# Graph convolution, selective scan and mixture-of-experts block over 2048 rows

A Trainium2 kernel in raw Bass, and a series of changes to it. Each change is traced through the code, then its result is given.

The 2048 rows are handled as four chunks of 512; `phase` gives the pieces between the opening and the closing a time, so that one chunk's scan runs beside the former chunk's expert layer and the next chunk's projections. `program` turns this into a head, a loop body and a tail, and each engine plays its own pieces in that order. TensorE fills PSUM banks, of which `SPARE` is shared by several kinds of piece and counted by `spare_read`; ScalarE evacuates and applies table functions, VectorE runs the scans and expert products, and GpSimd prepares rows and gates. SBUF buffers are reused under other names: `low` and `rest` lie in `xh`, and `ln1p` is `xth`. Ordering between engines is by counting semaphores, most of whose thresholds are computed from the chunk number, and dependent instructions of one engine are mostly ordered in the same way.

## The inputs

The reference program's inputs, by name, type and shape:

~~~text
x: float32 [2048, 128]
adj: float32 [2048, 2048]
L0_gnn_gcn_w: float32 [128, 128]
L0_gnn_gcn_b: float32 [128]
L0_gnn_ln_g: float32 [128]
L0_gnn_ln_b: float32 [128]
L0_gnn_w_in: float32 [128, 512]
L0_gnn_conv_w: float32 [256, 4]
L0_gnn_conv_b: float32 [256]
L0_gnn_w_xp: float32 [256, 40]
L0_gnn_w_dt: float32 [8, 256]
L0_gnn_b_dt: float32 [256]
L0_gnn_A_log: float32 [256, 16]
L0_gnn_D_skip: float32 [256]
L0_gnn_w_out: float32 [256, 128]
L0_ffn_router_w: float32 [8, 128]
L0_ffn_w1: float32 [8, 341, 128]
L0_ffn_w2: float32 [8, 128, 341]
L0_ffn_w3: float32 [8, 341, 128]
~~~

## The kernel

This version passes the check below. Parts that the changes do not touch are left out, as marked.

~~~python
from contextlib import ExitStack
import concourse.bass as bass
from concourse import mybir
F32 = mybir.dt.float32
BF16 = mybir.dt.bfloat16
U32 = mybir.dt.uint32
ALU = mybir.AluOpType
ACT = mybir.ActivationFunctionType
P = 128
L = 2048
D = 128
DI = 256
HALVES = DI // P
NS = 16
RANK = 8
TAPS = 4
E = 8
HID = 341
EPS = 1e-5
T = 512
CHUNKS = L // T
J = T // P
JT = L // P
PIECE = 4
PIECES = JT // PIECE
HT = [128, 128, HID - 256]
STEPS = E * len(HT)
BC0 = 32
PRE = TAPS - 1
OWN_ALONE = (2, 4, 6, 8, 10, 12, 13, 14, 15)
OWN_BESIDE = (13, 14, 15)
def first(k):
    return isinstance(k, int) and k == 0
def last(k):
    return isinstance(k, int) and k == CHUNKS - 1
def own_states(k):
    return OWN_ALONE if first(k) else OWN_BESIDE
def shared(n_own):
    return NS - n_own - 1
def adds_before(k):
    return 0 if first(k) else shared(len(OWN_ALONE)) + (k - 1) * shared(len(OWN_BESIDE))
def own_before(k):
    return 0 if first(k) else len(OWN_ALONE) + 1 + (k - 1) * (len(OWN_BESIDE) + 1)
SPARE_USERS = ("graph_g", "graph_turn", "x", "z", "xp", "dt", "gate_x")
AFTER = {"u": ("x", 1), "graph_rows": ("graph_g", 0)}
STATE_PIECES = {"decay": -4, "row_b": -4, "drive": -4, "row_c": 1, "scan": 5, "weigh": 10, "keep": 15, "add": 25}
BESIDE = {
    "skip": (15,), "z": (30, 40), "w_out": (0,), "norm": (6,), "x_turn": (10,), "route": (20,),
    "x": (60, 70), "u": (86,), "xp": (90,), "dt": (100, 106), "soft": (120, 126),
    "gated": tuple(21 + 12 * e for e in range(E)), "gate_x": tuple(26 + 13 * e for e in range(E)), "ffn_open": (31,),
    "step": tuple(35 + s * 4.7 for s in range(STEPS)), "ffn_close": (146,), "ffn_out": (151,),
}
ALONE = {
    "skip": (15,), "z": (30, 40),
    "x": (70, 80), "u": (96,), "xp": (100,), "dt": (110, 116), "soft": (130, 136),
}
STAGE_A = {
    1: {"graph_z": (0,), "graph_g": (3,), "graph_rows": (6,), "graph_norm": (16,), "graph_turn": (18,)},
    2: {"graph": (17, 27, 37, 47), "graph_z": (51,), "graph_g": (54,), "graph_rows": (56,), "graph_norm": (66,), "graph_turn": (68,)},
    3: {"graph": (67, 77, 87, 97), "graph_z": (101,), "graph_g": (104,), "graph_rows": (106,), "graph_norm": (116,), "graph_turn": (118,)},
}
SHIFT = {"pe": {}, "act": {}, "dve": {}, "pool": {}}
OF_FORMER = ("w_out", "norm", "x_turn", "route", "gated", "gate_x", "ffn_open", "step", "ffn_close", "ffn_out")
OF_THIS = ("skip", "z")
def opening():
    kinds = [("graph", 0, 0), ("graph", 1, 0), ("graph", 2, 0), ("graph", 3, 0), ("graph_z", 0, 0), ("graph_g", 0, 0),
             ("graph", 0, 1), ("graph", 1, 1), ("graph_rows", 0, 0), ("graph_norm", 0, 0), ("graph_turn", 0, 0),
             ("x", 0, 0), ("x", 1, 0), ("graph", 2, 1), ("u", 0, 0), ("xp", 0, 0), ("graph", 3, 1), ("dt", 0, 0), ("dt", 1, 0),
             ("soft", 0, 0), ("soft", 1, 0), ("turn_over", 0, 0), ("decay", 0, 0), ("row_b", 0, 0), ("drive", 0, 0)]
    return kinds
def closing(c):
    kinds = [("w_out", 0), ("norm", 0), ("x_turn", 0), ("route", 0), ("gated", 0), ("gated", 1), ("gate_x", 0), ("ffn_open", 0)]
    for s in range(STEPS):
        e = s // len(HT) + 1
        if s % len(HT) == 0 and e < E:
            if e + 1 < E:
                kinds.append(("gated", e + 1))
            kinds.append(("gate_x", e))
        kinds.append(("step", s))
    return [(what, i, c) for what, i in kinds + [("ffn_close", 0), ("ffn_out", 0)]]
def phase(engine, k, c, m):
    timed = []
    for what, at in STATE_PIECES.items():
        for i in range(NS):
            if 10 * i + at < 0:
                if m is not None:
                    timed.append((153, what, i, m))
            else:
                timed.append((10 * i + at, what, i, k))
    if m is not None:
        timed.append((151, "turn_over", 0, m))
    timed.append((170, "gate_y", 0, k))
    for what, times in (ALONE if c is None else BESIDE).items():
        chunk = c if what in OF_FORMER else k if what in OF_THIS else m
        if chunk is not None:
            timed += [(at, what, i, chunk) for i, at in enumerate(times)]
    if c is None:
# ... lines 98 to 101 left out
def numbered(order, spare_order, before):
    held = {piece: n for n, piece in enumerate(piece for piece in spare_order if piece[0] in SPARE_USERS)}
    out = []
    for what, i, chunk in order:
        if what in SPARE_USERS:
            n = held[what, i, chunk]
        elif what == "step":
            n = held["gate_x", i // len(HT), chunk] + 1
        elif what in AFTER:
            n = held[AFTER[what] + (chunk,)] + 1
        else:
            n = 0
        out.append((what, i, chunk, before + n))
    return out
def spares(order):
    return sum(piece[0] in SPARE_USERS for piece in order)
def program(engine):
    head = {e: opening() + phase(e, 0, None, 1) for e in ("pe", engine)}
    body = {e: phase(e, "k", "c", "m") for e in ("pe", engine)}
    tail = {e: phase(e, CHUNKS - 1, CHUNKS - 2, None) + closing(CHUNKS - 1) for e in ("pe", engine)}
    per_head, per_body = spares(head["pe"]), spares(body["pe"])
    def loop(c):
        chunk = {"c": c, "k": c + 1, "m": c + 2}
        return [(what, i, chunk[role], held + per_body * c) for what, i, role, held in numbered(body[engine], body["pe"], per_head)]
    return (numbered(head[engine], head["pe"], 0), loop,
            numbered(tail[engine], tail["pe"], per_head + per_body * (CHUNKS - 2)))
def build_kernel(nc, A, out):
    with ExitStack() as ctx:
        def sb(name, shape, dt=F32):
            return ctx.enter_context(nc.sbuf_tensor(name, shape, dt))
        def sem(name):
            return ctx.enter_context(nc.semaphore(name))
        def bank(name):
            return ctx.enter_context(nc.psum_tensor(name, [P, T], F32))
# ... lines 136 to 139 left out
        xn2 = sb("xn2", [P, J, D])
        gated = sb("gated", [P, 2, J, D])
        gx = sb("gx", [P, 4, T])
        th = sb("th", [P, 4, T])
# ... lines 144 to 187 left out
        def x_t(k):
            return h_t[:, bass.ds(k * T, T)]
# ... lines 190 to 200 left out
        ln1p = xth
        low = xh
        rest = xh[:, 0, :]
        stack_next = sb("stack_next", [P, T], BF16)
        dt_ = sb("dt_", [P, HALVES, T])
        dtu = sb("dtu", [P, HALVES, T])
        decay = sb("decay", [P, 2, HALVES, T])
        drive = sb("drive", [P, 2, HALVES, T])
        hs = sb("hs", [P, 2, HALVES, T])
        state = sb("state", [P, NS, HALVES])
# ... lines 211 to 234 left out
        C_ROW = bank("C_ROW")
        B_ROW = bank("B_ROW")
        SPARE = bank("SPARE")
        H1 = [bank(f"H1_{i}") for i in range(2)]
        H3 = [bank(f"H3_{i}") for i in range(2)]
        OUT = bank("OUT")
# ... lines 241 to 258 left out
        dve_mvg = sem("dve_mvg")
        pool_r1 = sem("pool_r1")
        dve_xn1 = sem("dve_xn1")
        dve_ffn_w = sem("dve_ffn_w")
        dve_c = sem("dve_c")
        dve_halved = sem("dve_halved")
        pool_c2 = sem("pool_c2")
        act_c = sem("act_c")
        pool_c = sem("pool_c")
        pe_x = sem("pe_x")
        pe_z = sem("pe_z")
        spare_read = sem("spare_read")
        act_xth = sem("act_xth")
        act_zth = sem("act_zth")
        dve_u = sem("dve_u")
        pool_stack = sem("pool_stack")
        pool_sz = sem("pool_sz")
        pe_xp = sem("pe_xp")
        pe_dt = sem("pe_dt")
        act_pre = sem("act_pre")
        act_ew = sem("act_ew")
        act_low = sem("act_low")
        act_ln = sem("act_ln")
        dve_dt = sem("dve_dt")
        dve_dtu = sem("dve_dtu")
        pe_B = sem("pe_B")
        pe_C = sem("pe_C")
        act_B = sem("act_B")
        act_keep = sem("act_keep")
        act_skip = sem("act_skip")
        dve_stack = sem("dve_stack")
        act_decay = sem("act_decay")
        pool_drive = sem("pool_drive")
        dve_scan = sem("dve_scan")
        dve_prod = sem("dve_prod")
        pool_y = sem("pool_y")
        dve_yg = sem("dve_yg")
        pe_wo = sem("pe_wo")
        dve_x2 = sem("dve_x2")
        dve_mv2 = sem("dve_mv2")
        pool_r2 = sem("pool_r2")
        dve_xn2 = sem("dve_xn2")
        pe_xt = sem("pe_xt")
# ... lines 302 to 316 left out
        pe_w2 = sem("pe_w2")
        act_out = sem("act_out")
        def over(ap, shape):
            return ap.broadcast_to(shape)
# ... lines 321 to 335 left out
        ] + [
            (w_dt[:], A["w_dt"]), (w_out[:], A["w_out"].rearrange("(h p) m -> p h m", p=P)),
            (router[:], A["router"]),
        ]
# ... lines 340 to 344 left out
        def _(sp):
            def load_x(q):
                rows = slice(q * PIECE, (q + 1) * PIECE)
                sp.dma_start(xn[:, rows, :], A["x"][:, rows, :]).then_inc(ld_x[q], 16)
            def load_piece(i):
                k, q = divmod(i, PIECES)
                if i >= 2:
                    sp.wait_ge(pe_adj, i - 1)
                sp.dma_start(adj_sb[:, i % 2], A["adj"][k, :, q * PIECE:(q + 1) * PIECE, :]).then_inc(ld_adj[i % 2], 16)
            def load_res(k):
                if not first(k):
                    sp.wait_ge(dve_x2, k)
                sp.dma_start(x_res[:], A["x"][:, bass.ds(k * J, J), :]).then_inc(ld_res, 16)
            def store(k):
                sp.wait_ge(act_out, k + 1)
                sp.dma_start(out[:, bass.ds(k * T, T)], out_sb[:]).then_inc(out_dma, 16)
            load_x(0)
# ... lines 362 to 387 left out
        def _(pe):
            head, loop, tail = program("pe")
            def piece(what, i, k, held):
                if what in SPARE_USERS and not (isinstance(held, int) and held == 0):
                    pe.wait_ge(spare_read, held)
                if what == "graph":
                    if i == 0 and not first(k):
                        pe.wait_ge(act_z, k)
                    if first(k):
                        pe.wait_ge(dve_xn1, i + 1)
                    pe.wait_ge(ld_adj[i % 2], 16 * ((k * PIECES + i) // 2 + 1))
# ... lines 399 to 402 left out
                elif what == "graph_g":
                    if first(k):
                        pe.wait_ge(ld_cst, 16 * len(small_loads))
                    pe.wait_ge(act_z, k + 1)
# ... lines 407 to 414 left out
                elif what == "x":
                    if first(k) and i == 0:
                        pe.wait_ge(ld_w, 16 * len(w_loads))
                        pe.wait_ge(dve_prep, 1)
# ... lines 419 to 422 left out
                elif what == "z":
                    pe.matmul(SPARE[:], w_in[:, DI + i * P:DI + (i + 1) * P], h_t[:, bass.ds(k * T + PRE, T)],
                              start=True, stop=True).then_inc(pe_z, 1)
                elif what == "xp":
                    pe.wait_ge(dve_u, k + 1)
                    for h in range(HALVES):
                        mm = pe.matmul(SPARE[:], w_xp[:, h, :], u[:, h, :], start=(h == 0), stop=(h == HALVES - 1))
                    mm.then_inc(pe_xp, 1)
                elif what == "dt":
                    pe.matmul(SPARE[:], w_dt[:, i * P:(i + 1) * P], xps[0:RANK, :], start=True, stop=True).then_inc(pe_dt, 1)
                elif what == "row_b":
                    if i == 0:
                        pe.wait_ge(dve_stack, k + 1)
                    if not first(k) or i >= 1:
                        pe.wait_ge(act_B, k * NS + i)
                    pe.matmul(B_ROW[:], over(pick[:, i:i + 1], [P, P]), stack[:], start=True, stop=True).then_inc(pe_B, 1)
                elif what == "row_c":
                    if not first(k) or i >= 1:
                        pe.wait_ge(dve_prod, k * NS + i)
                    pe.matmul(C_ROW[:], over(pick[:, NS + i:NS + i + 1], [P, P]), stack[:], start=True, stop=True).then_inc(pe_C, 1)
                elif what == "w_out":
                    pe.wait_ge(dve_yg, k + 1)
                    for j in range(J):
                        for h in range(HALVES):
                            mm = pe.matmul(H1[1][:, j * P:(j + 1) * P], yg[:, h, j * P:(j + 1) * P], w_out[:, h, :],
                                           start=(h == 0), stop=(h == HALVES - 1))
                    mm.then_inc(pe_wo, 1)
                elif what == "x_turn":
                    pe.wait_ge(dve_xn2, k + 1)
                    for j in range(J):
                        mm = pe.transpose(H3[0][:, j * P:(j + 1) * P], xn2[:, j, :], ident[:])
                    mm.then_inc(pe_xt, 1)
                elif what == "route":
                    pe.wait_ge(act_now, k + 1)
                    for j in range(J):
                        mm = pe.matmul(H3[1][:, j * E:(j + 1) * E], x_now[:, j * P:(j + 1) * P], router[:], start=True, stop=True)
                    mm.then_inc(pe_rt, 1)
                elif what == "gate_x":
                    pe.wait_ge(pool_gated, k * E + i + 1)
                    for j in range(J):
                        mm = pe.transpose(SPARE[:, j * P:(j + 1) * P], gated[:, i % 2, j, :], ident[:])
                    mm.then_inc(pe_gt, 1)
                elif what == "ffn_open":
                    pe.wait_ge(act_z, CHUNKS)
                    pe.wait_ge(dve_x2, k + 1)
                    pe.wait_ge(act_xt, k + 1)
                    for j in range(J):
                        mm = pe.matmul(OUT[:, j * P:(j + 1) * P], x2[:, j, :], ident[:], start=(j == 0), stop=False,
                                       skip_group_check=True)
                    mm.then_inc(pe_x2, 1)
                    pe.wait_ge(dve_lg, k + 1)
                elif what == "step":
                    e, m = divmod(i, len(HT))
                    M = HT[m]
                    col = e * HID + m * P
                    if i >= 2:
                        pe.wait_ge(dve_a1, k * STEPS + i - 1)
                    pe.matmul(H1[i % 2][0:M, :], w1[:, col:col + M], x_t(k), start=True, stop=True).then_inc(pe_h1, 1)
                    if m == 0:
                        pe.wait_ge(spare_read, held)
                    if i >= 2:
                        pe.wait_ge(dve_hid, k * STEPS + i - 1)
                    pe.matmul(H3[i % 2][0:M, :], w3[:, col:col + M], gx[:, e % 4, :], start=True, stop=True).then_inc(pe_h3, 1)
                    if i >= 2:
                        down(i - 2, k)
                elif what == "ffn_close":
                    down(STEPS - 2, k)
                    down(STEPS - 1, k)
            def down(i, c):
                e, m = divmod(i, len(HT))
                pe.wait_ge(dve_hid, c * STEPS + i + 1)
                pe.matmul(OUT[:], w2[0:HT[m], m, e, :], hid[0:HT[m], i % 3, :], start=False, stop=(i == STEPS - 1),
                          skip_group_check=True).then_inc(pe_w2, 1)
# ... lines 496 to 505 left out
        def _(act):
            head, loop, tail = program("act")
            def piece(what, i, k, held):
                if what == "graph_z":
                    act.wait_ge(pe_adj, PIECES * (k + 1))
                    if not first(k):
                        act.wait_ge(pe_g, k)
                    act.copy(z_sb[:], OUT[:]).then_inc(act_z, 1)
                elif what == "graph_g":
                    act.wait_ge(pe_g, k + 1)
                    if not first(k):
                        act.wait_ge(pe_ht, k)
                    act.copy(g_pre[:], SPARE[:].rearrange("p (j c) -> p j c", j=J)).then_inc(spare_read, 1)
                elif what == "graph_turn":
                    act.wait_ge(pe_ht, k + 1)
                    act.activation(h_t[:, bass.ds(PRE + k * T, T)], SPARE[:], ACT.Identity, scale=ln_g[:], bias=ln_b[:])\
                       .then_inc(spare_read, 1)
                elif what == "x":
                    if first(k):
                        act.wait_ge(dve_prep, 1)
                    act.wait_ge(pe_x, 2 * k + i + 1)
                    act.activation(xh[:, i, :], SPARE[:], ACT.Identity, bias=conv_bh[:, i:i + 1]).then_inc(spare_read, 1)
                elif what == "u":
                    act.wait_ge(spare_read, held)
                    act.activation(xth[:], xh[:], ACT.Tanh).then_inc(act_xth, 1)
                elif what == "z":
                    act.wait_ge(pe_z, 2 * k + i + 1)
                    act.copy(zh[:, i, :], SPARE[:]).then_inc(spare_read, 1)
                    if i == HALVES - 1:
                        act.wait_ge(spare_read, held + 1)
                        act.activation(zth[:], zh[:], ACT.Tanh).then_inc(act_zth, 1)
                elif what == "xp":
                    act.wait_ge(pe_xp, k + 1)
                    act.copy(xps[:], SPARE[:]).then_inc(spare_read, 1)
                elif what == "dt":
                    if i == 0 and not first(k):
                        act.wait_ge(pool_sz, k)
                    act.wait_ge(pe_dt, 2 * k + i + 1)
                    act.activation(pre[:, i, :], SPARE[:], ACT.Identity, bias=b_dt[:, i:i + 1]).then_inc(spare_read, 1)
                    if i == HALVES - 1:
                        act.wait_ge(spare_read, held + 1)
                        act.activation(ab[:], pre[:], ACT.Abs).then_inc(act_c, 1)
                        act.wait_ge(act_c, k + 1)
                        act.activation(ew[:], ab[:], ACT.Exp, scale=-1.0).then_inc(act_ew, 1)
                        act.wait_ge(act_ew, k + 1)
                        act.wait_ge(pool_stack, k + 1)
                        act.activation(low[:], ew[:], ACT.Identity, bias=1.0).then_inc(act_low, 1)
                        act.wait_ge(act_low, k + 1)
                        act.activation(ln1p[:], low[:], ACT.Ln).then_inc(act_ln, 1)
                elif what == "decay":
                    if i == 0:
                        act.wait_ge(dve_dt, k + 1)
                    if not first(k) or i >= 2:
                        act.wait_ge(dve_scan, 2 * (k * NS + i - 1))
                    for h in range(HALVES):
                        act.activation(decay[:, i % 2, h, :], dt_[:, h, :], ACT.Exp, scale=a_neg[:, h, i:i + 1]).then_inc(act_decay, 1)
                elif what == "row_b":
                    act.wait_ge(pe_B, k * NS + i + 1)
                    if not first(k) or i >= 2:
                        act.wait_ge(pool_drive, k * NS + i - 1)
                    act.copy(b_row[:, i % 2, :], B_ROW[:]).then_inc(act_B, 1)
                elif what == "keep":
                    act.wait_ge(dve_scan, 2 * (k * NS + i + 1))
                    act.copy(state[:, i, :], hs[:, i % 2, :, T - 1]).then_inc(act_keep, 1)
                elif what == "skip":
                    if not first(k):
                        act.wait_ge(dve_yg, k)
                    for h in range(HALVES):
                        act.activation(yown[:, h, :], u[:, h, :], ACT.Identity, scale=d_skip[:, h:h + 1]).then_inc(act_skip, 1)
                elif what == "x_turn":
                    act.wait_ge(pe_xt, k + 1)
                    act.copy(x_now[:], H3[0][:]).then_inc(act_now, 1)
                    act.copy(x_t(k), H3[0][:]).then_inc(act_xt, 1)
                elif what == "route":
                    act.wait_ge(dve_td, k + 1)
                    act.activation(top_e[:], top_d[:], ACT.Exp).then_inc(act_te, 1)
                elif what == "gate_x":
                    act.wait_ge(pe_gt, k * E + i + 1)
                    if i >= 4:
                        act.wait_ge(pe_h3, k * STEPS + len(HT) * (i - 3))
                    act.copy(gx[:, i % 4, :], SPARE[:]).then_inc(spare_read, 1)
                elif what == "step":
                    M = HT[i % len(HT)]
# ... lines 589 to 591 left out
                    act.activation(th[0:M, i % 4, :], H1[i % 2][0:M, :], ACT.Tanh).then_inc(act_th, 1)
                elif what == "ffn_out":
                    act.wait_ge(pe_w2, (k + 1) * STEPS)
                    act.copy(out_sb[:], OUT[:]).then_inc(act_out, 1)
            act.wait_ge(ld_cst, 16 * len(small_loads))
            act.activation(a_exp[:], a_log[:], ACT.Exp).then_inc(act_a, 1)
# ... lines 598 to 603 left out
            for p in tail:
                if p[0] == "w_out" and p[2] == CHUNKS - 1:
                    act.wait_ge(out_dma, 16 * (CHUNKS - 1))
                piece(*p)
        @block.vector
        def _(dve):
            head, loop, tail = program("dve")
            def row_stats(rows, stats, mv, own_stats, k, done):
                for j in range(J):
                    bn = dve.bn_stats(stats[:, j, :], rows[:, j, :])
                bn.then_inc(own_stats, 1)
                for j in range(J):
                    dve.wait_ge(ld_x[0], 16)
                    dve.wait_ge(own_stats, k + 1)
                    bn = dve.bn_aggr(mv[:, j, :], stats[:, j, :])
                bn.then_inc(done, 1)
            def norm_rows(dst, rows, mv, rs, tiles, done):
                for j in range(tiles):
                    last = dve.tensor_scalar(dst[:, j, :], rows[:, j, :], mv[:, j, 0:1], rs[:, j:j + 1], ALU.subtract, ALU.mult)
                last.then_inc(done, 1)
            def piece(what, i, k, held):
                if what == "graph_rows":
                    dve.wait_ge(spare_read, held)
                    dve.tensor_tensor(g_pre[:], g_pre[:],
                                      over(gcn_b[:].unsqueeze(1), [P, J, D]), ALU.add).then_inc(dve_g, 1)
                    dve.wait_ge(dve_g, k + 1)
                    dve.tensor_scalar(g_act[:], g_pre[:], 0.0, None, ALU.max).then_inc(own_relu, 1)
                    dve.wait_ge(own_relu, k + 1)
                    row_stats(g_act, statsg, mvg, own_gs, k, dve_mvg)
                elif what == "graph_norm":
                    dve.wait_ge(pool_rg, k + 1)
                    norm_rows(h_nrm, g_act, mvg, rsg, J, dve_hn)
                elif what == "u":
                    dve.wait_ge(act_xth, k + 1)
                    if not first(k):
                        dve.wait_ge(act_skip, 2 * k)
                    dve.scalar_tensor_tensor(u[:], xth[:], 1.0, xh[:], ALU.add, ALU.mult).then_inc(dve_u, 1)
                elif what == "soft":
                    if i == 0:
                        dve.wait_ge(act_ln, k + 1)
                        ins = dve.scalar_tensor_tensor(low[:], low[:], 1.0, ew[:], ALU.subtract, ALU.subtract)
                    else:
                        dve.wait_ge(own_s, 2 * k + 1)
                        ins = dve.tensor_tensor(low[:], ln1p[:], low[:], ALU.subtract)
                    ins.then_inc(own_s, 1)
                elif what == "turn_over":
                    dve.wait_ge(own_s, 2 * k + 2)
                    if not first(k):
                        dve.wait_ge(act_decay, 2 * k * NS)
                    dve.scalar_tensor_tensor(dt_[:], pre[:], 0.0, low[:], ALU.max, ALU.add).then_inc(dve_dt, 1)
                    if not first(k):
                        dve.wait_ge(pe_C, k * NS)
                    dve.tensor_copy(stack[:], stack_next[:]).then_inc(dve_stack, 1)
                    dve.wait_ge(dve_dt, k + 1)
                    if not first(k):
                        dve.wait_ge(pool_drive, k * NS)
                    dve.tensor_tensor(dtu[:], dt_[:], u[:], ALU.mult).then_inc(dve_dtu, 1)
                elif what == "weigh":
                    weigh(i, k)
                elif what == "scan":
                    if i == NS - 1:
                        own_add(NS - 2, k)
                        dve.wait_ge(pool_y, adds_before(k + 1))
                        dve.wait_ge(own_y, own_before(k + 1) - 2)
                        dve.tensor_tensor(yown[:], yown[:], yacc[:], ALU.add).then_inc(own_y, 1)
                    dve.wait_ge(pool_drive, k * NS + i + 1)
                    for h in range(HALVES):
                        dve.wait_ge(act_decay, 2 * (k * NS + i) + h + 1)
                        start = 0.0 if first(k) else state[:, i, h:h + 1]
                        if h == 0 and (not first(k) or i >= 2):
                            dve.wait_ge(act_keep, k * NS + i - 1)
                            dve.wait_ge(dve_prod, k * NS + i - 1)
                        dve.tensor_tensor_scan(hs[:, i % 2, h, :], decay[:, i % 2, h, :], drive[:, i % 2, h, :], start,
                                               ALU.mult, ALU.add).then_inc(dve_scan, 1)
                elif what == "gate_y":
                    own_add(NS - 1, k)
                    dve.wait_ge(own_y, own_before(k + 1))
                    dve.wait_ge(pool_sz, k + 1)
                    dve.tensor_tensor(yg[:], yown[:], sz[:], ALU.mult).then_inc(dve_yg, 1)
                elif what == "norm":
                    dve.wait_ge(pe_wo, k + 1)
                    dve.wait_ge(ld_res, 16 * (k + 1))
                    dve.tensor_tensor(x2[:], H1[1][:].rearrange("p (j c) -> p j c", j=J),
                                      x_res[:], ALU.add).then_inc(dve_x2, 1)
                    dve.wait_ge(dve_x2, k + 1)
                    row_stats(x2, stats2, mv2, own_n, k, dve_mv2)
                elif what == "x_turn":
                    dve.wait_ge(pool_r2, k + 1)
                    norm_rows(xn2, x2, mv2, rs2, J, dve_xn2)
                elif what == "route":
                    route(k)
                elif what == "step":
                    M = HT[i % len(HT)]
                    dve.wait_ge(act_th, k * STEPS + i + 1)
                    dve.scalar_tensor_tensor(th[0:M, i % 4, :], th[0:M, i % 4, :], 1.0, H1[i % 2][0:M, :], ALU.add, ALU.mult)\
                       .then_inc(dve_a1, 1)
                    if i >= 1:
                        hidden(i - 1, k)
                elif what == "ffn_close":
                    hidden(STEPS - 1, k)
            def hidden(i, k):
                M = HT[i % len(HT)]
                dve.wait_ge(dve_a1, k * STEPS + i + 1)
                dve.wait_ge(pe_h3, k * STEPS + i + 1)
                if i >= 3:
                    dve.wait_ge(pe_w2, k * STEPS + i - 2)
                dve.tensor_tensor(hid[0:M, i % 3, :], th[0:M, i % 4, :], H3[i % 2][0:M, :], ALU.mult).then_inc(dve_hid, 1)
            def weigh(i, k):
                own = own_states(k)
                c_row = over(C_ROW[:].unsqueeze(1), [P, HALVES, T])
                if i - 1 in own and i - 1 != NS - 2:
                    own_add(i - 1, k)
                dve.wait_ge(pe_C, k * NS + i + 1)
                dve.wait_ge(dve_scan, 2 * (k * NS + i + 1))
                if i in own:
                    if own.index(i) >= 1 or not first(k):
                        dve.wait_ge(own_y, own_before(k) + own.index(i) + (i == NS - 1))
                    dst = ptmp[:]
                else:
                    nth = [n for n in range(NS) if n not in own].index(i)
                    if nth == 0:
                        if not first(k):
                            dve.wait_ge(pe_wo, k)
                        dst = yacc[:]
# ... lines 728 to 732 left out
            def own_add(i, k):
                own = own_states(k)
                nth = own.index(i)
                dve.wait_ge(dve_prod, k * NS + i + 1)
                if nth == 0:
                    dve.wait_ge(act_skip, 2 * (k + 1))
                else:
                    dve.wait_ge(own_y, own_before(k) + nth + (i == NS - 1))
                dve.tensor_tensor(yown[:], yown[:], ptmp[:], ALU.add).then_inc(own_y, 1)
            def route(k):
                n = [0]
                def own(ins):
                    n[0] += 1
                    ins.then_inc(own_r, 1)
                    dve.wait_ge(own_r, ROUTE * k + n[0])
                dve.wait_ge(pe_rt, k + 1)
# ... lines 749 to 753 left out
                dve.wait_ge(own_r, ROUTE * k + J)
                dve.tensor_tensor(top_d[:], top[:], over(top[:, :, 0:1], [P, J, 8]), ALU.subtract).then_inc(dve_td, 1)
                for j in range(J):
                    dve.max_index(top_at[:, j, :], top[:, j, :], logits[:, j, :]).then_inc(own_r, 1)
# ... lines 758 to 771 left out
                own(dve.tensor_tensor(eq1, eq1, over(gate2[:, :, 1:2], [P, J, E]), ALU.mult))
                dve.tensor_tensor(gate, eq0, eq1, ALU.add).then_inc(dve_gate, 1)
                assert n[0] == ROUTE
            own_s, own_y, own_n, own_r, own_relu, own_gs = [sem(n) for n in ("own_s", "own_y", "own_n", "own_r", "own_relu", "own_gs")]
            ROUTE = 20
# ... lines 777 to 812 left out
        def _(pool):
            head, loop, tail = program("pool")
            def rstd(mv, ve, rs, n, own, at, done):
                pool.tensor_tensor(ve[:, :], mv[:, :, 1], eps_row[:, 0:n], ALU.add).then_inc(own, 1)
                pool.wait_ge(own, at + 1)
                pool.tensor_tensor(rs[:, :], ve[:, :], minus_half[:, 0:n], ALU.pow).then_inc(done, 1)
            def piece(what, i, k, held):
# ... lines 820 to 822 left out
                elif what == "z":
# ... lines 824 to 826 left out
                    if not first(k):
                        pool.wait_ge(dve_yg, k)
                    pool.tensor_tensor(zth[:], zth[:], over(one[:].unsqueeze(2), [P, HALVES, T]), ALU.add).then_inc(own_z, 1)
                    pool.wait_ge(own_z, k + 1)
                    pool.tensor_tensor(sz[:], zth[:], zh[:], ALU.mult).then_inc(pool_sz, 1)
                elif what == "xp":
# ... lines 833 to 837 left out
                    pool.wait_ge(own_b, at + 1)
                    pool.tensor_tensor(rest[64:128, :], xps[64:128, :], stack_next[64:128, :], ALU.subtract).then_inc(own_b, 1)
                    pool.wait_ge(own_b, at + 2)
                    pool.tensor_tensor(stack_next[64:128, :], rest[64:128, :], over(one[64:128, 0:1], [64, T]), ALU.mult).then_inc(own_b, 1)
                    pool.wait_ge(own_b, at + 3)
                    pool.tensor_tensor(rest[96:128, :], rest[96:128, :], stack_next[96:128, :], ALU.subtract).then_inc(own_b, 1)
                    pool.wait_ge(own_b, at + 4)
                    pool.tensor_tensor(stack_next[96:128, :], rest[96:128, :], over(one[96:128, 0:1], [32, T]), ALU.mult)\
                        .then_inc(pool_stack, 1)
                    pool.wait_ge(pool_stack, k + 1)
                elif what == "drive":
                    if i == 0:
# ... lines 850 to 860 left out
                elif what == "gated":
# ... lines 862 to 865 left out
                    pool.tensor_tensor(gated[:, i % 2], xn2[:], over(gate[:, :, i:i + 1], [P, J, D]), ALU.mult)\
                        .then_inc(pool_gated, 1)
            def add(i, k):
                ours = [n for n in range(NS) if n not in own_states(k)]
                if i not in ours[1:]:
                    return
                nth = ours.index(i)
                pool.wait_ge(dve_prod, k * NS + i + 1)
                if nth >= 2:
                    pool.wait_ge(pool_y, adds_before(k) + nth - 1)
                pool.tensor_tensor(yacc[:], yacc[:], prod[:, nth % 2], ALU.add).then_inc(pool_y, 1)
            own_z, own_b, own_g = sem("own_z"), sem("own_b"), sem("own_g")
            pool.memset(minus_half[:], -0.5).then_inc(pool_set, 1)
# ... lines 879 to 896 left out
def kernel(x, adj, L0_gnn_gcn_w, L0_gnn_gcn_b, L0_gnn_ln_g, L0_gnn_ln_b, L0_gnn_w_in, L0_gnn_conv_w,
# ... lines 898 to 902 left out
    def tiles(a):
        a = np.asarray(a)
        return a.reshape(-1, P, a.shape[1]).transpose(1, 0, 2)
    def channels(v):
        return np.asarray(v).reshape(HALVES, P).T
# ... lines 908 to 928 left out
    for name, a in arrays.items():
        a = np.ascontiguousarray(a)
        sent[f"in_{name}"] = a
        args[name] = nc.dram_tensor(f"in_{name}", a.shape, mybir.dt.from_np(a.dtype), kind="ExternalInput").ap()
    out = nc.dram_tensor("out_t", (D, L), F32, kind="ExternalOutput").ap()
# ... lines 934 to 937 left out
~~~

## The check

Each version is built for the chip and then run in the instruction-level simulator with its race detector on. The run must end, and the outputs must be finite and agree with the reference within bounds. A version can fail by a data race (a PSUM bank conflict among them), a semaphore race, a deadlock, NaN or inf, wrong values, a read of memory that it has not written, or a refusal by the build. The simulator fills memory that was never written with NaN and refuses most reads of bytes that still belong to an earlier tile.

## Change 1, to the kernel above

~~~diff
--- before.py
+++ after.py
@@ -548,10 +548,7 @@
                         act.wait_ge(act_c, k + 1)
                         act.activation(ew[:], ab[:], ACT.Exp, scale=-1.0).then_inc(act_ew, 1)
                         act.wait_ge(act_ew, k + 1)
-                        act.wait_ge(pool_stack, k + 1)
-                        act.activation(low[:], ew[:], ACT.Identity, bias=1.0).then_inc(act_low, 1)
-                        act.wait_ge(act_low, k + 1)
-                        act.activation(ln1p[:], low[:], ACT.Ln).then_inc(act_ln, 1)
+                        act.activation(ln1p[:], ew[:], ACT.Ln, bias=1.0).then_inc(act_ln, 1)
                 elif what == "decay":
                     if i == 0:
                         act.wait_ge(dve_dt, k + 1)
~~~

The change makes ScalarE compute `ln1p` directly from `ew` with a bias of one, removing the write of `low` and the waits on `pool_stack` and `act_low`. Two things are to be checked: whether GpSimd's use of `rest` is ordered before VectorE writes `low`, and whether `low` holds one plus `ew` when VectorE's first `soft` piece reads it.

`rest` is `xh[:, 0, :]` and `low` is `xh`. In GpSimd's `xp` piece, `rest[64:128, :]` receives `xps` minus `stack_next`, then `rest[96:128, :]` is rewritten, and only the last instruction raises `pool_stack`. VectorE's first `soft` piece waits for `act_ln` alone. With the edit, ScalarE reaches the `Ln` of chunk 0 through `pe_dt`, `spare_read`, `act_c` and `act_ew`, which TensorE and ScalarE raise; the deleted `act.wait_ge(pool_stack, k + 1)` was the step of this chain that included GpSimd's `xp` piece.

So `act_ln` can reach 1 while GpSimd is still among its `own_b` steps. VectorE then executes `dve.scalar_tensor_tensor(low[:], low[:], 1.0, ew[:], ALU.subtract, ALU.subtract)`, reading `xh` with nothing ordering it after GpSimd's writes to `rest`. That is a data race in chunk 0.

The second place fails too. The deleted `Identity` line put one plus `ew` into `low`; now the subtraction starts from the `x` values of `xh`, partly overwritten through `rest`. That would give wrong outputs, but these are compared only after the run, whereas the race arises at this read.

Verdict: it fails with a data race.

Result: the version failed with a data race.

~~~text
RaceCondition: Single-core race (core 0)
READ(xh) without proper synchronization with prior op WRITE(xh) which is Pool instruction #23, but this READ is only synchronized with Pool instructions through #21.
Prior Instruction I-4131 :  PL TensorTensor wait:S[own_b]>=1 out=[dt.float32@xh_set+65536:[[1024, 64], [1, 512]]] in=[dt.float32@xps_set+32768:[[512, 64], [1, 512]], dt.bfloat16@stack_next_set+32768:[[512, 64], [1, 512]]] op=AluOpType.subtract  update:S[own_b]++1
[cut]
~~~

## Change 2, to the kernel above

~~~diff
--- before.py
+++ after.py
@@ -530,12 +530,16 @@
                     act.activation(xth[:], xh[:], ACT.Tanh).then_inc(act_xth, 1)
                 elif what == "z":
                     act.wait_ge(pe_z, 2 * k + i + 1)
+                    if i == 0:
+                        act.wait_ge(dve_dt, k + 1)
                     act.copy(zh[:, i, :], SPARE[:]).then_inc(spare_read, 1)
                     if i == HALVES - 1:
                         act.wait_ge(spare_read, held + 1)
                         act.activation(zth[:], zh[:], ACT.Tanh).then_inc(act_zth, 1)
                 elif what == "xp":
                     act.wait_ge(pe_xp, k + 1)
+                    if not first(k):
+                        act.wait_ge(pool_stack, k)
                     act.copy(xps[:], SPARE[:]).then_inc(spare_read, 1)
                 elif what == "dt":
                     if i == 0 and not first(k):
~~~

The change adds two ScalarE waits: on `dve_dt` at `k + 1` before the first `z` copy, and on `pool_stack` at `k` before the `xp` copy of later chunks. Two things are to be checked: whether `dve_dt` reaches `k + 1` without work that ScalarE issues after that copy, and whether `pool_stack` reaches `k` without anything that depends on that `xp` copy.

`dve_dt` rises once per chunk, in `turn_over`, which stands in `opening` for chunk 0 and at time 151 of the preceding phase for later chunks. It needs `soft`, hence `act_ln` from ScalarE's `dt`, and for later chunks the 32 decays of each former chunk, the last at time 146. ScalarE's `decay` piece 0 of chunk k, in `opening` or at 153 of the preceding phase, already executes `act.wait_ge(dve_dt, k + 1)`. The `z` pieces of chunk k come at 30 and 40 of the next phase, so the count is already there when the new wait is reached.

`pool_stack` also rises once per chunk, at the end of GpSimd's `xp` piece. The value k belongs to chunk k - 1, whose `xps` an earlier ScalarE copy wrote. ScalarE's `dt` piece 1 of chunk k - 1 executes `act.wait_ge(pool_stack, k + 1)` with its own chunk number, so it waits for this same k. For chunk 1 that `dt` is in `opening` and the copy at 100; for chunk 2 they are at 116 of the head's phase and 90 of the loop. Neither wait can close a circle.

Verdict: it passes the check.

Result: the version passed the check.

## Change 3, to the kernel above

~~~diff
--- before.py
+++ after.py
@@ -463,6 +463,8 @@
                         mm = pe.transpose(SPARE[:, j * P:(j + 1) * P], gated[:, i % 2, j, :], ident[:])
                     mm.then_inc(pe_gt, 1)
                 elif what == "ffn_open":
+                    if last(k):
+                        pe.wait_ge(act_out, k)
                     pe.wait_ge(act_z, CHUNKS)
                     pe.wait_ge(dve_x2, k + 1)
                     pe.wait_ge(act_xt, k + 1)
@@ -524,6 +526,8 @@
                     if first(k):
                         act.wait_ge(dve_prep, 1)
                     act.wait_ge(pe_x, 2 * k + i + 1)
+                    if i == 0 and not first(k):
+                        act.wait_ge(dve_dt, k)
                     act.activation(xh[:, i, :], SPARE[:], ACT.Identity, bias=conv_bh[:, i:i + 1]).then_inc(spare_read, 1)
                 elif what == "u":
                     act.wait_ge(spare_read, held)
~~~

The change makes TensorE wait for `act_out` at `k` before the last chunk's `ffn_open`, and ScalarE wait for `dve_dt` at `k` before the first `x` piece of later chunks. Two things are to be checked: whether `dve_dt` reaches `k` without work that ScalarE issues after that wait, and whether `act_out` reaches `k` without matmuls that TensorE issues after its own.

The first `x` piece of chunk k stands at 70 of the head's phase for chunk 1 and at 60 of the loop's phases for chunks 2 and 3. The count k of `dve_dt` comes from `turn_over` of chunk k - 1, in `opening` or at 151 of an earlier phase. ScalarE has already waited for that count in `decay` piece 0 of chunk k - 1, in `opening` or at 153, which precedes `x` in its queue. The new wait therefore needs nothing issued after it.

`last(k)` holds only for the integer 3, so TensorE's new wait stands in `closing` and asks `act_out` for 3. The third increment is `ffn_out` of chunk 2, at 151 of the tail's phase. It waits for `pe_w2` at 3 × 24 = 72, and the last two of those matmuls are issued by `ffn_close` at 146, before `closing` begins.

Moreover, TensorE's `route` of chunk 3, ahead of `ffn_open`, waits for `act_now` at 4. ScalarE raises that in `closing`, behind `ffn_out` of chunk 2 on its strict FIFO queue. The wait adds no circle, and data and counts are unchanged.

Verdict: it passes the check.

Result: the version passed the check.
